# A change to a kernel

A Trainium2 kernel in Tile for eight cores. Each change is traced through the code before it is run; then its result is given, and at the end why.

## The inputs

From the reference program:

~~~python
kernel_name = 'mk_vit_tower_d1_tok_img256_r4_616a53'
~~~

The reference program's inputs, by name, type and shape, before any split over the cores:

~~~text
x: bfloat16 [32, 64, 64, 1]
L0_tok_p_w: bfloat16 [32, 3]
L0_tok_p_b: bfloat16 [32]
L0_tok_fw: bfloat16 [4, 2, 32, 32, 12, 12, 2]
L0_tok_w1_w: bfloat16 [4, 32, 32]
L0_tok_w1_b: bfloat16 [4, 32]
L0_tok_w2_w: bfloat16 [4, 32, 32]
L0_tok_w2_b: bfloat16 [4, 32]
L0_tok_q1_w: bfloat16 [4, 32]
L0_tok_q1_b: bfloat16 [4]
L0_tok_q2_w: bfloat16 [1, 4]
L0_tok_q2_b: bfloat16 [1]
L0_attn_Wq: bfloat16 [64, 512]
L0_attn_bq: bfloat16 [512]
L0_attn_Wk: bfloat16 [64, 512]
L0_attn_bk: bfloat16 [512]
L0_attn_Wv: bfloat16 [64, 512]
L0_attn_bv: bfloat16 [512]
L0_attn_Wu: bfloat16 [512, 64]
L0_attn_bu: bfloat16 [64]
L0_ffn_Wq_pk: bfloat16 [64, 512]
L0_ffn_pk_keys: bfloat16 [2, 64, 8, 32]
L0_ffn_Wq: bfloat16 [64, 512]
L0_ffn_keys_table: bfloat16 [32768, 64]
L0_ffn_values_table: bfloat16 [32768, 64]
L0_ffn_Wo: bfloat16 [512, 64]
~~~

## The kernel

This version passes the check below.

~~~python
import ml_dtypes
import numpy as np
import concourse.bass as bass
from concourse import mybir
F = mybir.ActivationFunctionType
OP = mybir.AluOpType
AX = mybir.AxisListType
BF = mybir.dt.bfloat16
HF = mybir.dt.float16
FP = mybir.dt.float32
def input_shard_spec():
    return {"x": (("core_a", "core_b", "hbm"), None, None, None)}
def V(t, p0, pn, off, dims):
    b = t[p0:p0 + pn]
    return bass.AP(b.tensor, b.offset + off, [list(b.ap[0])] + [list(d) for d in dims])
def _dft():
    n = np.arange(64)
    th = 2 * np.pi / 64
    kx = np.r_[0:12, 52:64]
    ky = np.arange(12)
    cyy, syy = np.cos(th * np.outer(n, ky)) / 8, np.sin(th * np.outer(n, ky)) / 8
    cxx, sxx = np.cos(th * np.outer(n, kx)) / 8, np.sin(th * np.outer(n, kx)) / 8
    wy = np.where(ky == 0, 1.0, 2.0)
    FY = np.zeros((2, 64, 2, 12, 2))
    for o in range(2):
        FY[o, :, o, :, 0] = cyy
        FY[o, :, o, :, 1] = -syy
    FY = FY.reshape(128, 48)
    IX = np.zeros((12, 2, 2, 2, 2, 2, 64))
    for h in range(2):
        for b in range(2):
            C, S = cxx[:, h * 12:h * 12 + 12].T, sxx[:, h * 12:h * 12 + 12].T
            IX[:, h, b, 0, 0, b] = C
            IX[:, h, b, 1, 0, b] = -S
            IX[:, h, b, 0, 1, b] = S
            IX[:, h, b, 1, 1, b] = C
    IX = np.concatenate([IX.reshape(96, 256), np.zeros((1, 256))])
    IX[96, :128] = 0.125
    IY = np.zeros((2, 16, 4, 2, 4, 32))
    FN = np.zeros((4, 32, 2, 4, 12, 2))
    for o in range(4):
        for u in range(2):
            IY[0, :12, o, u, o] = (cyy.T * wy[:, None])[:, 32 * u:32 * u + 32]
            IY[1, :12, o, u, o] = (-syy.T * wy[:, None])[:, 32 * u:32 * u + 32]
            FN[o, :, u, o, :, 0] = cyy[32 * u:32 * u + 32]
            FN[o, :, u, o, :, 1] = -syy[32 * u:32 * u + 32]
    IY = IY.reshape(128, 256)
    FN = FN.reshape(128, 192)
    FX = np.zeros((2, 64, 2, 2, 12, 2, 2))
    for h in range(2):
        for b in range(2):
            C, S = cxx[:, h * 12:h * 12 + 12], sxx[:, h * 12:h * 12 + 12]
            FX[b, :, 0, h, :, b, 0] = C
            FX[b, :, 0, h, :, b, 1] = -S
            FX[b, :, 1, h, :, b, 0] = S
            FX[b, :, 1, h, :, b, 1] = C
    FX = FX.reshape(128, 192)
    lin = np.linspace(0.0, 1.0, 64).astype(np.float32).astype(np.float64)
    gx = np.broadcast_to(lin[:, None], (64, 64))
    gy = gx.T
    CG = np.zeros((4, 32, 2, 3, 12, 2, 2))
    for s, g in ((1, gx), (2, gy), (3, np.ones((64, 64)))):
        z = np.fft.fft2(g, norm="ortho")
        for h in range(2):
            for a in range(3):
                for j in range(4):
                    zz = z[kx[h * 12:h * 12 + 12], 4 * a + j]
                    CG[j, s, h, a, :, :, 0] = zz.real[:, None]
                    CG[j, s, h, a, :, :, 1] = zz.imag[:, None]
    CG = CG.reshape(128, 288)
    I128 = np.eye(128)
    D32 = np.tile(np.eye(32), (4, 1))
    SO = np.zeros((32, 4, 4, 32))
    for o in range(4):
        SO[:, o, o] = 1.0
    SO = SO.reshape(128, 128)
    LG = np.repeat(np.eye(32), 4, axis=0)
    return dict(FY=FY, IX=IX, IY=IY, FX=FX, CG=CG, I128=I128, D32=D32, FN=FN, SO=SO, LG=LG)
def _pack16():
    d = _dft()
    cols, off, o = [], {}, 0
    for k in ("I128", "FY", "FX", "CG", "IX", "IY", "FN", "D32", "SO", "LG"):
        m = np.zeros((128, d[k].shape[1]), np.float16)
        m[:d[k].shape[0]] = d[k].astype(np.float16)
        off[k] = o
        o += m.shape[1]
        cols.append(m)
    return np.ascontiguousarray(np.concatenate(cols, 1)), off
def _pack32():
    lin = np.linspace(0.0, 1.0, 64).astype(np.float32)
    i = np.tile(np.arange(64), 2)
    m = np.zeros((128, 128 + 64 + 3), np.float32)
    m[:, :128] = np.eye(128)
    m[:, 128:192] = lin[None]
    m[:, 192] = lin[i]
    m[:, 193] = (i > 0)
    m[:, 194] = -1.0 * (np.arange(128) % 64 >= 48)
    return m
def _packb():
    i = np.tile(np.arange(64), 2)[:, None]
    j = np.arange(64)[None]
    m = np.zeros((128, 256), np.float32)
    m[:, :64] = np.where(j >= i, -1e30, 0.0)
    m[:, 64:128] = np.where(j <= i, 0.0, -1e30)
    m[:, 128:] = np.eye(128)
    return m
def _packsel():
    m = np.zeros((2, 2, 8, 8, 2, 64), np.float32)
    for b in range(2):
        for p in range(8):
            m[:, b, p, p, b] = 1.0
    return m.reshape(32, 1024).astype(ml_dtypes.bfloat16)
def kernel(tc, ins, outs):
    _body(tc, ins, outs, None)
def _body(tc, ins, outs, dbg):
    from contextlib import ExitStack
    nc = tc.nc
    out = outs[0]
    PSUM = bass.MemoryType.PSUM
    p16, O16 = _pack16()
    c16_d = nc.inline_tensor(p16, name="c16")
    c32_d = nc.inline_tensor(_pack32(), name="c32")
    cb_d = nc.inline_tensor(_packb(), name="cbf")
    sel_d = nc.inline_tensor(_packsel(), name="sel")
    mm = nc.tensor.matmul
    def tap(name, ap):
        if dbg is not None and name in dbg:
            nc.gpsimd.dma_start(out=dbg[name], in_=ap)
    EG = mybir.EngineType
    def after(eng):
        for i in reversed(nc.cur_bb.bb.instructions):
            if i.engine == eng and "DMA" not in type(i).__name__:
                return tc.issue_after(i)
        raise RuntimeError("no instruction")
    flip = [0]
    def evac(out_, in_, eng=None):
        if eng is None:
            flip[0] ^= 1
            eng = "a" if flip[0] else "v"
        if eng == "a":
            nc.scalar.copy(out_, in_)
        elif eng == "v":
            nc.vector.tensor_copy(out_, in_)
        else:
            nc.gpsimd.tensor_copy(out_, in_)
    es = ExitStack()
    with es:
        cst = es.enter_context(tc.tile_pool(name="cst", bufs=1))
        tokes = es.enter_context(ExitStack())
        fwp = tokes.enter_context(tc.tile_pool(name="fwp", bufs=2))
        tk = tokes.enter_context(tc.tile_pool(name="tk", bufs=1))
        xs = cst.tile([128, 2, 64], BF, name="xs")
        c16 = cst.tile([128, p16.shape[1]], HF, name="c16t")
        c32 = cst.tile([128, 195], FP, name="c32t")
        cb = cst.tile([128, 256], BF, name="cbt")
        pcat = tk.tile([32, 32], BF, name="pcat")
        w1n = tk.tile([128, 32], BF, name="w1n")
        w2n = tk.tile([128, 32], BF, name="w2n")
        w2k = tk.tile([32, 4, 32], BF, name="w2k")
        q1T = tk.tile([32, 4], BF, name="q1T")
        b1r = tk.tile([128, 4, 32], BF, name="b1r")
        b2r = tk.tile([64, 4], BF, name="b2r")
        b2s = tk.tile([64, 4], FP, name="b2s")
        bsum = tk.tile([32, 5], BF, name="bsum")
        qbc = cst.tile([128, 9], BF, name="qbc")
        fws = []
        def load_fw(l, mid=None):
            t = fwp.tile([128, 9216], BF, name="fw", tag="fw")
            for h in range(2):
                src = ins["L0_tok_fw"][l, h].rearrange("i o x y c -> i (o x y c)")
                nc.sync.dma_start(out=t[64 * h:64 * h + 32, :], in_=src)
                if mid and h == 0:
                    mid()
                nc.sync.dma_start(out=t[64 * h + 32:64 * h + 64, 0:9215], in_=src[:, 1:9216])
            fws.append(t)
        nc.vector.memset(pcat[:], 0.0)
        nc.sync.dma_start(out=xs[:], in_=ins["x"][:, :, :, :].rearrange("(bp b2) x y c -> (b2 x) bp (y c)", bp=2))
        with nc.allow_non_contiguous_dma(reason="tiny"):
            nc.scalar.dma_start(out=pcat[:, 0:3], in_=ins["L0_tok_p_w"][:, :])
            nc.scalar.dma_start(out=pcat[:, 3:4], in_=ins["L0_tok_p_b"][:].rearrange("(p o) -> p o", o=1))
        def early():
            nc.sync.dma_start(out=c16[:], in_=c16_d[:, :])
            nc.sync.dma_start(out=w1n[:], in_=ins["L0_tok_w1_w"].rearrange("l o i -> (l o) i"))
            nc.sync.dma_start(out=w2n[:], in_=ins["L0_tok_w2_w"].rearrange("l o i -> (l o) i"))
        load_fw(0, early)
        nc.scalar.preload_act_table(F.Exp)
        with nc.allow_non_contiguous_dma(reason="tiny"):
            nc.gpsimd.dma_start(out=b1r[96:97, :, :], in_=ins["L0_tok_w1_b"].rearrange("(u l) o -> u l o", u=1))
            for g in range(2):
                nc.gpsimd.dma_start(out=b2r[32 * g:32 * g + 32, :], in_=ins["L0_tok_w2_b"].rearrange("l o -> o l"))
            nc.gpsimd.dma_start(out=w2k[:], in_=ins["L0_tok_w2_w"].rearrange("l o i -> o l i"))
            nc.gpsimd.dma_start(out=q1T[:], in_=ins["L0_tok_q1_w"].rearrange("m i -> i m"))
        nc.gpsimd.dma_start(out=c32[:], in_=c32_d[:, :])
        nc.gpsimd.dma_start(out=cb[:], in_=cb_d[:, :])
        with nc.allow_non_contiguous_dma(reason="tiny"):
            nc.gpsimd.dma_start(out=bsum[:, 0:4], in_=ins["L0_tok_w2_b"].rearrange("l o -> o l"))
            nc.gpsimd.dma_start(out=bsum[:, 4:5], in_=ins["L0_tok_p_b"][:].rearrange("(p o) -> p o", o=1))
            nc.gpsimd.dma_start(out=qbc[:, 0:4], in_=ins["L0_tok_q1_b"][:].partition_broadcast(128))
            nc.gpsimd.dma_start(out=qbc[:, 4:8], in_=ins["L0_tok_q2_w"].rearrange("u m -> (u m)").partition_broadcast(128))
            nc.gpsimd.dma_start(out=qbc[:, 8:9], in_=ins["L0_tok_q2_b"][:].partition_broadcast(128))
        load_fw(1)
        o_ = lambda k, w, p0=0, pn=128, e=0: c16[p0:p0 + pn, O16[k] + e:O16[k] + e + w]
        I16 = o_("I128", 128)
        I32 = c32[:, 0:128]
        Ib = cb[:, 128:256]
        wqkv = cst.tile([65, 3, 512], BF, name="wqkv")
        wu = cst.tile([128, 4, 64], BF, name="wu")
        bu = cst.tile([1, 64], BF, name="bu")
        wpk = cst.tile([64, 8, 2, 32], BF, name="wpk")
        wfq = cst.tile([64, 512], BF, name="wfq")
        wo = cst.tile([128, 4, 64], BF, name="wo")
        kn = cst.tile([64, 2, 256], BF, name="kn")
        def load_weights():
            for i, n in enumerate("qkv"):
                nc.sync.dma_start(out=wqkv[0:64, i, :], in_=ins["L0_attn_W" + n][:, :])
                nc.sync.dma_start(out=wqkv[64:65, i, :], in_=ins["L0_attn_b" + n][:].rearrange("(u e) -> u e", u=1))
            nc.sync.dma_start(out=wu[:], in_=ins["L0_attn_Wu"].rearrange("(k p) e -> p k e", p=128))
            nc.sync.dma_start(out=bu[:], in_=ins["L0_attn_bu"][:].rearrange("(u e) -> u e", u=1))
            for p in range(2):
                nc.sync.dma_start(out=wpk[:, :, p, :], in_=ins["L0_ffn_Wq_pk"][:, p * 256:p * 256 + 256].rearrange("e (h d) -> e h d", h=8))
            nc.sync.dma_start(out=wfq[:], in_=ins["L0_ffn_Wq"][:, :])
            nc.sync.dma_start(out=wo[:], in_=ins["L0_ffn_Wo"].rearrange("(k p) e -> p k e", p=128))
            nc.sync.dma_start(out=kn[:], in_=ins["L0_ffn_pk_keys"].rearrange("p k h d -> k p (h d)"))
        ones = cst.tile([1, 128], BF, name="ones")
        nc.gpsimd.memset(ones[:], 1.0)
        zt = cst.tile([128, 256], HF, name="zt")
        nc.gpsimd.memset(zt[:], 0.0)
        mhalf = cst.tile([128, 2], FP, name="mhalf")
        nc.gpsimd.memset(mhalf[:], -0.5)
        tabA = cst.tile([128, 6, 2, 32, 64], BF, name="tabA")
        K0s = cst.tile([128, 2, 64], BF, name="K0s")
        K0P = cst.tile([128, 2, 2, 128], BF, name="K0P")
        K1X = cst.tile([128, 2, 16, 64], BF, name="K1X")
        KB = cst.tile([64, 8, 2, 64], BF, name="KB")
        KP = cst.tile([128, 8, 8, 128], BF, name="KP")
        KS = cst.tile([128, 8, 2, 128], BF, name="KS")
        Q = [cst.tile([128, 256], HF, name="Q%d" % h) for h in range(8)]
        def load_tab(t, h, hs):
            for i, n in enumerate(("keys", "values")):
                for b in range(2):
                    src = ins["L0_ffn_%s_table" % n][h * 4096:(h + 1) * 4096, :].rearrange(
                        "(i b k) d -> b i (k d)", b=2, k=32)[b]
                    nc.sync.dma_start(out=V(t, 64 * b, 64, (hs * 2 + i) * 2048, [[1, 2048]]), in_=src)
        def prep_keys():
            nc.gpsimd.memset(KB[:], 0.0)
            nc.gpsimd.memset(K0P[:], 0.0)
            nc.gpsimd.memset(KS[32:64], 0.0)
            nc.gpsimd.tensor_copy(V(KS, 32, 32, 0, [[64, 32], [1, 32]]), V(c16, 32, 32, O16["D32"], [[0, 32], [1, 32]]))
            nc.gpsimd.memset(KS[64:66], 0.0)
            nc.gpsimd.memset(V(KS, 64, 2, 32, [[64, 32], [1, 32]]), 1.0)
            for p in range(2):
                for hg in range(2):
                    ps = bank()
                    mm(ps[:, 0:64], lhsT=kn[:, p, hg * 128:hg * 128 + 128], rhs=I16[0:64, 0:64], start=True, stop=True)
                    if p == 0:
                        evac(K0s[:, hg], ps[:, 0:64], "v")
                        for c in range(2):
                            for hl in range(2):
                                nc.gpsimd.tensor_copy(V(K0P, 0, 128, hg * 256 + c * 128 + 32 + hl * 16, [[64, 2], [8, 2], [1, 8]]),
                                                      V(K0s, 0, 128, hg * 64 + c * 8, [[16, 2], [32, 2], [1, 8]]))
                    else:
                        evac(K1X[:, hg, 0], ps[:, 0:64], "v")
                        nc.gpsimd.tensor_copy(K1X[:, hg, 1:16], V(K1X, 0, 128, hg * 1024, [[0, 15], [1, 64]]))
            for hh in range(4):
                hs = slice(32 * hh, 32 * hh + 32)
                for g in range(2):
                    nc.sync.dma_start(out=V(KP, 64 * g, 32, hh * 1024, [[4096, 2], [1, 1024]]), in_=K1X[hs].rearrange("d g r i -> d g (r i)"))
                nc.sync.dma_start(out=V(KB, 0, 32, hh * 128, [[512, 2], [1, 64]]), in_=K0s[hs])
                nc.sync.dma_start(out=V(KB, 32, 32, hh * 128 + 64, [[512, 2], [1, 64]]), in_=K1X[hs, :, 0, :])
                nc.sync.dma_start(out=V(KS, 0, 32, hh * 256, [[1024, 2], [1, 256]]), in_=K0P[hs].rearrange("d g c m -> d g (c m)"))
        H = tk.tile([128, 3, 12, 4, 2, 4, 2], HF, name="H")
        X1 = tk.tile([128, 2, 8, 16, 4], HF, name="X1")
        Y = tk.tile([128, 2, 2, 12, 32], HF, name="Y")
        nc.vector.memset(Y[:], 0.0)
        W1B = tk.tile([128, 4, 4, 32], BF, name="W1B")
        WE = tk.tile([128, 4, 32], BF, name="WE")
        WEN = tk.tile([128, 4, 32], BF, name="WEN")
        w2p = tk.tile([128, 4, 32], BF, name="w2p")
        w1p = tk.tile([128, 4, 32], BF, name="w1p")
        coef = tk.tile([128, 4, 8, 4], FP, name="coef")
        BASE = tk.tile([128, 2, 4, 64], FP, name="BASE")
        BS = tk.tile([128, 2, 2, 4, 64], HF, name="BS")
        pq = tokes.enter_context(tc.tile_pool(name="pq", bufs=1, space=PSUM))
        pp = tokes.enter_context(tc.tile_pool(name="pp", bufs=7, space=PSUM))
        bank = lambda: pp.tile([128, 512], FP, name="pb", tag="pb")
        ps = bank()
        xh = tk.tile([128, 128], HF, name="xh")
        nc.vector.tensor_copy(xh[:], xs[:].rearrange("p a b -> p (a b)"))
        mm(ps[:, 0:128], lhsT=xh[:], rhs=I16, start=True, stop=True)
        xT = tk.tile([128, 128], HF, name="xT")
        evac(xT[:], ps[:, 0:128], "a")
        ps = bank()
        mm(ps[:, 0:48], lhsT=xT[:], rhs=o_("FY", 48), start=True, stop=True)
        evac(Y[:, :, :, :, 0], ps[:, 0:48].rearrange("p (b k c) -> p b c k", b=2, k=12), "a")
        nc.vector.memset(H[:], 0.0)
        nc.vector.memset(W1B[:], 0.0)
        nc.vector.memset(X1[:], 0.0)
        ps = bank()
        pc4 = tk.tile([32, 4, 32], BF, name="pc4")
        nc.vector.tensor_copy(pc4[:], V(pcat, 0, 32, 0, [[0, 4], [1, 32]]))
        mm(ps[:, 0:32], lhsT=pc4[:].rearrange("p j i -> p (j i)"), rhs=I16[0:32, 0:32], start=True, stop=True)
        evac(WE[:, 3, :], ps[:, 0:32], "v")
        nc.vector.tensor_copy(w2p[:], V(w2n, 0, 128, 0, [[0, 4], [1, 32]]))
        nc.vector.tensor_copy(w1p[:], V(w1n, 0, 128, 0, [[0, 4], [1, 32]]))
        ps = bank()
        mm(ps[:, 0:128], lhsT=w2p[:].rearrange("p j i -> p (j i)"), rhs=I16, start=True, stop=True)
        evac(WE[:, 0:3, :], ps[:, 0:96].rearrange("p (l i) -> p l i", l=3), "v")
        nc.vector.tensor_scalar(WEN[:], WE[:], -1.0, None, op0=OP.mult)
        ps = bank()
        mm(ps[:, 0:128], lhsT=w1p[:].rearrange("p j i -> p (j i)"), rhs=I16, start=True, stop=True)
        for j in range(4):
            evac(W1B[32 * j:32 * j + 32, :, j, :], ps[32 * j:32 * j + 32, 0:128].rearrange("p (l o) -> p l o", l=4), "v")
        def stepD(first):
            Z = tk.tile([128, 2, 3, 12, 4, 2], HF, name="Z", tag="Z", bufs=2)
            for bp in range(2):
                ps = bank()
                for a in range(3):
                    for ci in range(2):
                        mm(V(ps, 0, 128, a * 48, [[144, 2], [1, 48]]),
                           lhsT=V(Y, 0, 128, bp * 768 + ci * 384 + a * 128, [[1, 128]]),
                           rhs=o_("FX", 96, e=96 * ci), start=(ci == 0), stop=(ci == 1))
                zo = V(Z, 0, 128, bp * 4, [[8, 72], [1, 4]])
                if first:
                    nc.vector.tensor_tensor(zo, ps[:, 0:288].rearrange("p (n k) -> p n k", k=4),
                                            o_("CG", 288).rearrange("p (n k) -> p n k", k=4), op=OP.add)
                else:
                    evac(zo, ps[:, 0:288].rearrange("p (n k) -> p n k", k=4))
            return Z
        def stepE(Z, idx, first):
            for j in range(4):
                ps = bank()
                if not first:
                    for h in range(1, 2):
                        mm(ps[64 * h:64 * h + 64, 0:288], lhsT=I16[64 * h:64 * h + 64, 64 * h:64 * h + 64],
                           rhs=V(H, 64 * h, 64, h * 8 + j * 16, [[64, 36], [1, 8]]),
                           start=True, stop=False, tile_position=(64 * h, 64 * h))
                pj = slice(32 * j, 32 * j + 32)
                for h in range(2):
                    g0, g1 = 64 * h, 64 * h + 32
                    st = first or h == 0
                    mm(ps[g0:g0 + 32, 0:288], lhsT=WE[pj, idx, :], rhs=V(Z, 32 * j, 32, h * 288, [[1, 288]]),
                       start=st, stop=True, tile_position=(32 * j, g0))
                    mm(V(ps, g1, 32, 0, [[2, 144]]), lhsT=WEN[pj, idx, :], rhs=V(Z, 32 * j, 32, h * 288 + 1, [[2, 144]]),
                       start=st, stop=st, tile_position=(32 * j, g1))
                    mm(V(ps, g1, 32, 1, [[2, 144]]), lhsT=WE[pj, idx, :], rhs=V(Z, 32 * j, 32, h * 288, [[2, 144]]),
                       start=st, stop=True, tile_position=(32 * j, g1))
                for h in range(2):
                    Hv = V(H, 64 * h, 64, h * 8 + j * 16, [[64, 36], [1, 8]])
                    pv = ps[64 * h:64 * h + 64, 0:288].rearrange("p (n k) -> p n k", k=8)
                    if h == 0 and not first:
                        nc.vector.tensor_tensor(Hv, pv, Hv, op=OP.add)
                    else:
                        evac(Hv, pv, "va"[h])
        Z = stepD(True)
        stepE(Z, 3, True)
        tap("H0", H[:])
        def qcoef():
            ps = bank()
            mm(ps[:, 0:4], lhsT=w2k[:].rearrange("o l i -> o (l i)"), rhs=q1T[:], start=True, stop=True)
            cc_ = tk.tile([128, 4], FP, name="cc_")
            evac(cc_[:], ps[:, 0:4], "v")
            ce = tk.tile([128, 32, 4], HF, name="ce")
            nc.vector.tensor_tensor(ce[:], V(c16, 0, 128, O16["LG"], [[1, 32], [0, 4]]), V(cc_, 0, 128, 0, [[0, 32], [1, 4]]), op=OP.mult)
            ps = bank()
            mm(ps[:, 0:128], lhsT=o_("SO", 128), rhs=ce[:].rearrange("p a m -> p (a m)"), start=True, stop=True)
            evac(coef[:], ps[:, 0:128].rearrange("p (l s m) -> p l s m", l=4, s=8), "v")
        qf = cst.tile([128, 9], FP, name="qf")
        def base():
            bs1 = tk.tile([32, 1], FP, name="bs1")
            nc.vector.tensor_reduce(bs1[:], bsum[:], axis=AX.X, op=OP.add)
            bs2 = tk.tile([32, 2], BF, name="bs2")
            nc.vector.tensor_copy(bs2[:, 0:1], bs1[:])
            nc.vector.tensor_tensor(bs2[:, 1:2], bs1[:], bs2[:, 0:1], op=OP.subtract)
            ps = bank()
            for k in range(3):
                mm(ps[:, 4 * k:4 * k + 4], lhsT=V(pcat, 0, 32, k, [[0, 128]]), rhs=q1T[:], start=True, stop=True)
            mm(ps[:, 12:16], lhsT=V(bs2, 0, 32, 0, [[0, 128]]), rhs=q1T[:], start=True, stop=False)
            mm(ps[:, 12:16], lhsT=V(bs2, 0, 32, 1, [[0, 128]]), rhs=q1T[:], start=False, stop=True)
            cA = tk.tile([128, 16], FP, name="cA")
            evac(cA[:], ps[:, 0:16], "v")
            nc.vector.tensor_copy(qf[:], qbc[:])
            nc.vector.tensor_tensor(cA[:, 12:16], cA[:, 12:16], qf[:, 0:4], op=OP.add)
            cx = tk.tile([128, 4], FP, name="cx")
            nc.vector.scalar_tensor_tensor(cx[:], cA[:, 4:8], c32[:, 192:193], cA[:, 12:16], op0=OP.mult, op1=OP.add)
            for m in range(4):
                t = tk.tile([128, 64], FP, name="bt", tag="bt", bufs=2)
                nc.vector.tensor_scalar(t[:], c32[:, 128:192], cA[:, 8 + m:9 + m], cx[:, m:m + 1], op0=OP.mult, op1=OP.add)
                for bp in range(2):
                    nc.vector.scalar_tensor_tensor(BASE[:, bp, m, :], xs[:, bp, :], cA[:, m:m + 1], t[:], op0=OP.mult, op1=OP.add)
            nc.gpsimd.tensor_copy(BS[:, 0], BASE[:])
            nc.gpsimd.tensor_tensor(BS[:, 1], BASE[:], BS[:, 0], op=OP.subtract)
        with after(EG.DVE):
            qcoef()
        qacc = pq.tile([128, 2, 256], FP, name="qacc")
        with after(EG.PE):
            mm(qacc[:].rearrange("p a b -> p (a b)"), lhsT=I16, rhs=V(zt, 0, 128, 0, [[0, 2], [1, 256]]), start=True, stop=False)
        qrs, rrs = [], []
        def qmm(l):
            for og in range(8):
                for bp in range(2):
                    for half in range(2):
                        mm(qacc[:, bp, half * 128:half * 128 + 128], lhsT=rrs[l][:, bp, half, og, :],
                           rhs=qrs[l][:, og].rearrange("p m y -> p (m y)"), start=False, stop=False)
        nc.gpsimd.tensor_scalar(b2s[:], b2r[:], 64.0, None, op0=OP.mult)
        for l in range(4):
            nc.gpsimd.tensor_scalar(V(X1, 96, 1, 0, [[512, 2], [64, 8], [1, 4]]), V(b1r, 96, 1, l * 32, [[0, 2], [4, 8], [1, 4]]),
                                    64.0, None, op0=OP.mult)
            QR = tk.tile([128, 8, 4, 32], HF, name="QR", tag="QR", bufs=2)
            nc.gpsimd.tensor_tensor(QR[:].rearrange("p a m y -> p (a m) y"),
                                    V(c16, 0, 128, O16["D32"], [[0, 32], [1, 32]]),
                                    V(coef, 0, 128, l * 32, [[1, 32], [0, 32]]), op=OP.mult)
            qrs.append(QR)
            W = fws[l]
            G = tk.tile([128, 2, 36, 2, 4], HF, name="G", tag="G", bufs=2)
            for k, (q0, qn) in enumerate(((0, 32), (32, 4))):
                ps = bank()
                for q in range(q0, q0 + qn):
                    a, x = divmod(q, 12)
                    for j in range(4):
                        mm(ps[32 * j:32 * j + 32, (q - q0) * 16:(q - q0) * 16 + 16],
                           lhsT=V(W, 0, 128, x * 24 + a * 8 + j * 2, [[288, 32]]),
                           rhs=V(H, 0, 128, q * 64 + j * 16, [[1, 16]]), start=True, stop=True, tile_position=(0, 32 * j))
                for bp in range(2):
                    evac(G[:, bp, q0:q0 + qn].rearrange("p q h k -> p (q h) k"), V(ps, 0, 128, bp * 4, [[8, 2 * qn], [1, 4]]), "av"[bp])
            if l == 0:
                load_weights()
            if l + 2 < 4:
                load_fw(l + 2)
            if l == 1:
                for g in range(2):
                    nc.sync.dma_start(out=KP[64 * g + 32:64 * g + 64, :, :, :].rearrange("r h p i -> r h (p i)"),
                                      in_=bass.AP(sel_d, 0, [[1024, 32], [0, 8], [1, 1024]]))
            if l >= 2:
                for h in range(3):
                    load_tab(tabA, (l - 2) * 3 + h, (l - 2) * 3 + h)
            if l == 2:
                with after(EG.DVE):
                    prep_keys()
            if l < 3:
                for g in range(2):
                    hd = V(H, 32 * g, 32, g, [[2, 4]])
                    nc.gpsimd.tensor_scalar(hd, hd, b2s[32 * g:32 * g + 32, l:l + 1], None, op0=OP.add)
            for bp in range(2):
                ps = bank()
                for a in range(3):
                    mm(ps[0:96, 128 * a:128 * a + 128], lhsT=V(G, 0, 128, bp * 288 + a * 96, [[1, 96]]),
                       rhs=W1B[:, l].rearrange("p j o -> p (j o)"), start=True, stop=True)
                evac(X1[0:96, bp, :, 0:12, :], ps[0:96, 0:384].rearrange("p (k g o) -> p g k o", k=12, g=8), "av"[bp])
            T = tk.tile([128, 2, 8, 128], HF, name="T", tag="T", bufs=1)
            for bp in range(2):
                for oq in range(2):
                    ps = bank()
                    for o in range(4):
                        og = oq * 4 + o
                        for c in range(2):
                            mm(ps[64 * c:64 * c + 64, o * 128:o * 128 + 128],
                               lhsT=X1[:, bp, og].rearrange("p k o -> p (k o)"),
                               rhs=o_("IX", 128, e=128 * c), start=True, stop=True, tile_position=(0, 64 * c))
                    evac(T[:, bp, oq * 4:oq * 4 + 4, :], ps[:].rearrange("p (o x) -> p o x", o=4), "av"[oq])
            Rr = tk.tile([128, 2, 2, 8, 128], HF, name="R", tag="R", bufs=2)
            rrs.append(Rr)
            for bp in range(2):
                for oq in range(2):
                    for half in range(2):
                        ps = bank()
                        mm(ps[:], lhsT=o_("IY", 128, e=128 * half), rhs=T[:, bp, oq * 4:oq * 4 + 4, :].rearrange("p o x -> p (o x)"),
                           start=True, stop=True)
                        ro = Rr[:, bp, half, oq * 4:oq * 4 + 4, :].rearrange("p o x -> p (o x)")
                        if half == 0:
                            nc.scalar.activation(ro, ps[:], F.Relu)
                        else:
                            nc.vector.tensor_scalar(ro, ps[:], 0.0, None, op0=OP.max)
            if l == 0:
                tap("R0", Rr[:])
            if l < 3:
                for bp in range(2):
                    for oq in range(2):
                        ps = bank()
                        for o in range(4):
                            for half in range(2):
                                mm(ps[:, o * 96:o * 96 + 96], lhsT=Rr[:, bp, half, oq * 4 + o, :], rhs=o_("FN", 96, e=96 * half),
                                   start=(half == 0), stop=(half == 1))
                        evac(Y[:, bp, :, :, oq * 16:oq * 16 + 16], V(ps, 0, 128, 0, [[1, 2], [2, 12], [24, 16]]))
                Z = stepD(False)
                stepE(Z, l, False)
                if l == 0:
                    tap("H1", H[:])
            if l > 0:
                qmm(l - 1)
            if l == 3:
                for bp in range(2):
                    for half in range(2):
                        for v in range(2):
                            mm(qacc[:, bp, half * 128:half * 128 + 128], lhsT=I16,
                               rhs=V(BS, 0, 128, v * 512 + bp * 256 + half * 32, [[64, 4], [1, 32]]), start=False, stop=False)
            if l == 1:
                with after(EG.DVE):
                    base()
        qmm(3)
        mm(qacc[:].rearrange("p a b -> p (a b)"), lhsT=I16, rhs=V(zt, 0, 128, 0, [[0, 2], [1, 256]]), start=False, stop=True)
        h0 = cst.tile([128, 2, 64], FP, name="h0")
        hm = cst.tile([128, 4, 2, 64], FP, name="hm")
        for bp in range(2):
            nc.scalar.activation(hm[:, :, bp, :].rearrange("p m (h y) -> p h m y", h=2),
                                 qacc[:, bp, :].rearrange("p (h m y) -> p h m y", m=4, h=2), F.Relu)
        nc.vector.tensor_scalar(h0[:], hm[:, 0], qf[:, 4:5], qf[:, 8:9], op0=OP.mult, op1=OP.add)
        for m in range(1, 4):
            nc.vector.scalar_tensor_tensor(h0[:], hm[:, m], qf[:, 4 + m:5 + m], h0[:], op0=OP.mult, op1=OP.add)
        for b in range(2):
            tap("h0%d" % b, h0[:, b, :])
        tokes.close()
        def layernorm(src, nT):
            ag = sm.tile([128, 2, 2], FP, name="ag", tag="ag")
            for bp in range(2):
                st = sm.tile([128, 6], FP, name="st", tag="st")
                nc.vector.bn_stats(st[:], src[:, bp, :])
                nc.vector.bn_aggr(ag[:, bp, :], st[:])
            rs = sm.tile([128, 2], FP, name="rs", tag="rs")
            ve = sm.tile([128, 2], FP, name="ve", tag="ve")
            nc.vector.tensor_scalar(ve[:], ag[:, :, 1], 1e-5, None, op0=OP.add)
            nc.gpsimd.tensor_tensor(rs[:], ve[:], mhalf[:], op=OP.pow)
            for bp in range(2):
                nn = sm.tile([128, 64], HF, name="nn", tag="nn")
                nc.vector.tensor_scalar(nn[:], src[:, bp, :], ag[:, bp, 0:1], rs[:, bp:bp + 1], op0=OP.subtract, op1=OP.mult)
                ps = pm.tile([128, 512], FP, name="pm", tag="pm")
                mm(ps[0:64, 0:128], lhsT=nn[:], rhs=I16, start=True, stop=True)
                evac(nT[0:64, bp * 128:bp * 128 + 128], ps[0:64, 0:128], "av"[bp])
        h2 = cst.tile([128, 2, 64], FP, name="h2")
        with tc.tile_pool(name="sm", bufs=2) as sm, tc.tile_pool(name="at", bufs=1) as at, \
                tc.tile_pool(name="pm", bufs=4, space=PSUM) as pm, \
                tc.tile_pool(name="psc", bufs=2, space=PSUM) as psc:
            pbank = lambda: pm.tile([128, 512], FP, name="pm", tag="pm")
            nT = at.tile([65, 256], HF, name="nT")
            nc.gpsimd.memset(nT[64:65, :], 1.0)
            layernorm(h0, nT)
            qk = at.tile([128, 2, 4, 256], HF, name="qk")
            for hp in range(0, 4, 2):
                for i in range(2):
                    ps = pbank()
                    for u in range(2):
                        mm(ps[:, u * 256:u * 256 + 256], lhsT=wqkv[:, i, (hp + u) * 128:(hp + u + 1) * 128], rhs=nT[:], start=True, stop=True)
                    qo = qk[:, i, hp:hp + 2, :].rearrange("p a b -> p (a b)")
                    if i == 0:
                        nc.scalar.mul(qo, ps[:], 0.125)
                    else:
                        evac(qo, ps[:], "v")
            vv = at.tile([128, 2, 512], HF, name="vv")
            sps = []
            for bp in range(2):
                sp = psc.tile([128, 2, 512], FP, name="sp", tag="sp")
                for v in range(2):
                    mm(sp[:, v, 0:256], lhsT=Ib, rhs=V(cb, 0, 128, 0, [[0, 4], [1, 64]]), start=True, stop=False)
                for h in range(8):
                    r = 64 * (h % 2)
                    for b2 in range(2):
                        tsl = slice(bp * 128 + b2 * 64, bp * 128 + b2 * 64 + 64)
                        mm(sp[64 * b2:64 * b2 + 64, h % 2, (h // 2) * 64:(h // 2) * 64 + 64], lhsT=qk[r:r + 64, 0, h // 2, tsl],
                           rhs=qk[r:r + 64, 1, h // 2, tsl], start=False, stop=(h >= 6), tile_position=(r, 64 * b2))
                sps.append(sp)
            ebs, pts = [], {}
            for bp in range(2):
                for v in range(2):
                    mx = sm.tile([128, 4], FP, name="mx", tag="mx", bufs=4)
                    nc.vector.tensor_reduce(mx[:], sps[bp][:, v, 0:256].rearrange("p (h j) -> p h j", h=4), axis=AX.X, op=OP.max, negate=True)
                    eb = sm.tile([128, 4, 64], HF, name="eb", tag="eb", bufs=4)
                    for k in range(4):
                        nc.scalar.activation(eb[:, k, :], sps[bp][:, v, k * 64:k * 64 + 64], F.Exp, bias=mx[:, k:k + 1])
                    ebs.append(eb)
            for bp in range(2):
                ps = pbank()
                mm(ps[:], lhsT=nT[:, bp * 128:bp * 128 + 128], rhs=wqkv[:, 2, :], start=True, stop=True)
                evac(vv[:, bp, :], ps[:], "va"[bp])
            for bp in range(2):
                for v in range(2):
                    eb = ebs[bp * 2 + v]
                    sv = sm.tile([128, 4], FP, name="sv", tag="sv", bufs=4)
                    nc.vector.tensor_reduce(sv[:], eb[:], axis=AX.X, op=OP.add)
                    rv = sm.tile([128, 4], FP, name="rv", tag="rv", bufs=4)
                    nc.vector.reciprocal(rv[:], sv[:])
                    pb = sm.tile([128, 4, 64], HF, name="pbt", tag="pbt", bufs=4)
                    nc.vector.scalar_tensor_tensor(pb[:], eb[:], c32[:, 193:194], V(rv, 0, 128, 0, [[1, 4], [0, 64]]), op0=OP.mult, op1=OP.mult)
                    tp = pbank()
                    for k in range(4):
                        for b2 in range(2):
                            r = 64 * b2
                            mm(tp[r:r + 64, k * 64:k * 64 + 64], lhsT=pb[r:r + 64, k, :], rhs=I16[r:r + 64, r:r + 64],
                               start=True, stop=True, tile_position=(r, r))
                    pt = sm.tile([128, 4, 64], HF, name="pt", tag="pt", bufs=4)
                    evac(pt[:].rearrange("p h i -> p (h i)"), tp[:, 0:256], "a")
                    pts[bp, v] = pt
            OT = at.tile([128, 4, 256], HF, name="OT")
            for bp in range(2):
                op_ = psc.tile([128, 2, 512], FP, name="sp", tag="sp")
                for v in range(2):
                    c = 64 * v
                    for k in range(4):
                        for b2 in range(2):
                            r = 64 * b2
                            mm(op_[c:c + 64, b2, k * 64:k * 64 + 64], lhsT=vv[r:r + 64, bp, (2 * k + v) * 64:(2 * k + v) * 64 + 64],
                               rhs=pts[bp, v][r:r + 64, k, :], start=True, stop=True, tile_position=(r, c))
                for b2 in range(2):
                    evac(OT[:, :, bp * 128 + b2 * 64:bp * 128 + b2 * 64 + 64], op_[:, b2, 0:256].rearrange("p (k t) -> p k t", k=4), "av"[b2])
                fp = pbank()
                mm(fp[:, 0:64], lhsT=ones[:], rhs=bu[:], start=True, stop=False)
                for k in range(4):
                    mm(fp[:, 0:64], lhsT=OT[:, k, bp * 128:bp * 128 + 128], rhs=wu[:, k, :], start=False, stop=(k == 3))
                nc.vector.tensor_tensor(h2[:, bp, :], fp[:, 0:64], h0[:, bp, :], op=OP.add)
            for b in range(2):
                tap("h2%d" % b, h2[:, b, :])
        res = cst.tile([128, 2, 64], BF, name="res")
        with tc.tile_pool(name="sm2", bufs=2) as sm, tc.tile_pool(name="ff", bufs=1) as ff, \
                tc.tile_pool(name="pu", bufs=2, space=PSUM) as pu, tc.tile_pool(name="pk", bufs=1, space=PSUM) as pk, \
                tc.tile_pool(name="pm3", bufs=2, space=PSUM) as pm, tc.tile_pool(name="pt3", bufs=1, space=PSUM) as ptk:
            abank = lambda: pm.tile([128, 512], FP, name="pm", tag="pm")
            tbank = lambda: ptk.tile([128, 512], FP, name="pt", tag="pt")
            n2T = ff.tile([64, 256], HF, name="n2T")
            q2 = ff.tile([64, 8, 256], HF, name="q2")
            tabB = ff.tile([128, 2, 2, 32, 64], BF, name="tabB")
            for h in range(2):
                load_tab(tabB, 6 + h, h)
            QM = [ff.tile([128, 2, 256], HF, name="QM%d" % h) for h in range(8)]
            rz = [ff.tile([128, 2], FP, name="rz%d" % h) for h in range(8)]
            C2 = [ff.tile([128, 2, 2], HF, name="C2%d" % h) for h in range(8)]
            OT = [ff.tile([128, 256], HF, name="OT2%d" % k) for k in range(4)]
            ORD = {EG.PE, EG.Activation, EG.DVE, EG.Pool}
            RECT = [(0, 1, 16), (1, 1, 8), (2, 2, 5), (4, 4, 3), (8, 8, 1)]
            clk = [-100]
            AB, TB = [-200, -200], [-200]
            def grab(B):
                while True:
                    for i, t in enumerate(B):
                        if t <= clk[0]:
                            B[i] = 10 ** 9
                            return i
                    yield 1
            def qproj(h, eng):
                ps = pu.tile([128, 1024], FP, name="up", tag="up")
                for u in range(2):
                    mm(ps[0:64, u * 256:u * 256 + 256], lhsT=wpk[:, h + u].rearrange("e p d -> e (p d)"), rhs=n2T[:], start=True, stop=True)
                for u in range(2):
                    evac(Q[h + u][0:64, :], ps[0:64, u * 256:u * 256 + 256], eng[u])
            def q2proj(h):
                for v in range(0, 4, 2):
                    ps = pu.tile([128, 1024], FP, name="up", tag="up")
                    for u in range(2):
                        mm(ps[0:64, u * 256:u * 256 + 256], lhsT=wfq[:, (h + v + u) * 64:(h + v + u) * 64 + 64], rhs=n2T[:], start=True, stop=True)
                    nc.scalar.mul(q2[0:64, h + v:h + v + 2, :].rearrange("p a b -> p (a b)"), ps[0:64, 0:512], 0.125)
            def topk(h, eng, d1=4, d2=4, d3=1):
                tb = yield from grab(TB)
                ps = tbank()
                for bp in range(2):
                    mm(ps[:, bp * 128:bp * 128 + 128], lhsT=Q[h][0:64, bp * 128:bp * 128 + 128],
                       rhs=KB[:, h].rearrange("p a b -> p (a b)"), start=True, stop=True)
                yield 1
                A = sm.tile([128, 2, 2, 16], FP, name="A", tag="A")
                for w in range(2):
                    ss = [ps[:, w * 128 + p * 64:w * 128 + p * 64 + 64] for p in range(2)]
                    ts = [sm.tile([128, 64], FP, name="tt", tag="tt", bufs=4) for p in range(2)]
                    for p in range(2):
                        nc.vector.max(A[:, w, p, 0:8], ss[p])
                    for p in range(2):
                        nc.vector.match_replace(ts[p][:], A[:, w, p, 0:8], ss[p], -3e38)
                    for p in range(2):
                        nc.vector.max(A[:, w, p, 8:16], ts[p][:])
                    if w == 0:
                        yield 1
                TB[tb] = clk[0] + 1
                Cd = sm.tile([128, 2, 54], FP, name="Cd", tag="Cd")
                o = 0
                for (r0, rn, sn) in RECT:
                    eng.tensor_tensor(V(Cd, 0, 128, o, [[54, 2], [sn, rn], [1, sn]]),
                                            V(A, 0, 128, r0, [[32, 2], [1, rn], [0, sn]]),
                                            V(A, 0, 128, 16, [[32, 2], [0, rn], [1, sn]]), op=OP.add)
                    o += rn * sn
                yield d1
                Vt = sm.tile([128, 2, 16], FP, name="Vt", tag="Vt")
                ts = [sm.tile([128, 54], FP, name="t2", tag="t2", bufs=4) for w in range(2)]
                for w in range(2):
                    nc.vector.max(Vt[:, w, 0:8], Cd[:, w, :])
                for w in range(2):
                    nc.vector.match_replace(ts[w][:], Vt[:, w, 0:8], Cd[:, w, :], -3e38)
                for w in range(2):
                    nc.vector.max(Vt[:, w, 8:16], ts[w][:])
                c = sm.tile([128, 2], FP, name="c", tag="c")
                nc.vector.scalar_tensor_tensor(c[:], Vt[:, :, 0], -60.0, Vt[:, :, 15], op0=OP.add, op1=OP.max)
                eng.tensor_scalar(c[:], c[:], -1.0, -0.0015, op0=OP.mult, op1=OP.add)
                cs = C2[h]
                eng.tensor_copy(cs[:, :, 0], c[:])
                eng.tensor_tensor(cs[:, :, 1], c[:], cs[:, :, 0], op=OP.subtract)
                ez = sm.tile([128, 2, 16], FP, name="ez", tag="ez")
                eng.tensor_tensor(ez[:], Vt[:], V(c, 0, 128, 0, [[1, 2], [0, 16]]), op=OP.add)
                yield d2
                nc.scalar.activation(ez[:], ez[:], F.Exp)
                tb = yield from grab(TB)
                ct = tbank()
                for bp in range(2):
                    mm(ct[64:66, bp * 128:bp * 128 + 128], lhsT=C2[h][:, bp, :], rhs=I16, start=True, stop=True, tile_position=(0, 64))
                yield d3
                evac(Q[h][64:66, :], ct[64:66, 0:256], "a")
                TB[tb] = clk[0] + 1
                yield d3
                ab = yield from grab(AB)
                sp = abank()
                for c_ in range(2):
                    mm(sp[:, c_ * 256:c_ * 256 + 256], lhsT=KS[0:66, h, c_, :], rhs=Q[h][0:66, :], start=True, stop=True)
                yield d3
                hi = sm.tile([128, 512], HF, name="hi", tag="hi")
                evac(hi[:], sp[:], "a")
                yield d3
                nc.vector.scalar_tensor_tensor(QM[h][:].rearrange("p c t -> p (c t)"), hi[:], c32[:, 194:195], sp[:], op0=OP.mult, op1=OP.add)
                AB[ab] = clk[0] + 1
                z = sm.tile([128, 2], FP, name="z", tag="z")
                nc.vector.tensor_reduce(z[:], ez[:], axis=AX.X, op=OP.add)
                nc.vector.reciprocal(rz[h][:], z[:])
            def attend(h, kv):
                kvs = sm.tile([128, 2, 128], HF, name="kvs", tag="kvs", bufs=4)
                for bp in range(2):
                    if h == 7 and bp == 1:
                        nc.vector.tensor_scalar(kvs[:, bp, :], kv[:, bp * 128:bp * 128 + 128], rz[h][:, bp:bp + 1], None, op0=OP.mult)
                    else:
                        nc.scalar.mul(kvs[:, bp, :], kv[:, bp * 128:bp * 128 + 128], rz[h][:, bp:bp + 1])
                if h == 0:
                    tap("kv0", kvs[:].rearrange("p a b -> p (a b)"))
                yield 1 if h > 5 else 2
                ab = yield from grab(AB)
                ps = abank()
                for bp in range(2):
                    mm(ps[0:64, bp * 128:bp * 128 + 128], lhsT=kvs[:, bp, 0:64], rhs=I16, start=True, stop=True)
                yield 1
                ks = sm.tile([64, 256], HF, name="ks", tag="ks")
                evac(ks[:], ps[0:64, 0:256], "a")
                AB[ab] = clk[0] + 1
                yield 1 if h > 5 else 2
                ab = yield from grab(AB)
                sp = abank()
                mm(sp[:, 0:128], lhsT=Ib, rhs=V(cb, 0, 128, 64, [[0, 2], [1, 64]]), start=True, stop=False)
                for bp in range(2):
                    for b2 in range(2):
                        tsl = slice(bp * 128 + b2 * 64, bp * 128 + b2 * 64 + 64)
                        mm(sp[64 * b2:64 * b2 + 64, bp * 64:bp * 64 + 64], lhsT=q2[:, h, tsl], rhs=ks[:, tsl],
                           start=False, stop=(bp == 1), tile_position=(0, 64 * b2))
                yield 1
                mx = sm.tile([128, 2], FP, name="mx", tag="mx")
                nc.vector.tensor_reduce(mx[:], sp[:, 0:128].rearrange("p (a j) -> p a j", a=2), axis=AX.X, op=OP.max, negate=True)
                yield 1
                eb = sm.tile([128, 2, 64], FP, name="eb", tag="eb")
                sv = sm.tile([128, 2], FP, name="sv", tag="sv")
                for bp in range(2):
                    nc.scalar.activation(eb[:, bp, :], sp[:, bp * 64:bp * 64 + 64], F.Exp, bias=mx[:, bp:bp + 1], accum_out=sv[:, bp:bp + 1])
                AB[ab] = clk[0] + 1
                yield 1
                rv = sm.tile([128, 2], FP, name="rv", tag="rv")
                nc.vector.reciprocal(rv[:], sv[:])
                pb = sm.tile([128, 2, 64], HF, name="pbt", tag="pbt")
                (nc.vector if h == 7 else nc.gpsimd).tensor_tensor(pb[:], eb[:], V(rv, 0, 128, 0, [[1, 2], [0, 64]]), op=OP.mult)
                yield 1 if h > 5 else 3
                ab = yield from grab(AB)
                tp = abank()
                for bp in range(2):
                    for b2 in range(2):
                        r = 64 * b2
                        mm(tp[r:r + 64, bp * 64:bp * 64 + 64], lhsT=pb[r:r + 64, bp, :], rhs=I16[r:r + 64, r:r + 64],
                           start=True, stop=True, tile_position=(r, r))
                yield 1
                pt = sm.tile([128, 2, 64], HF, name="pt", tag="pt")
                evac(pt[:].rearrange("p h i -> p (h i)"), tp[:, 0:128], "a")
                AB[ab] = clk[0] + 1
                yield 1 if h > 5 else 2
                c = 64 * (h % 2)
                for b2 in range(2):
                    r = 64 * b2
                    ab = yield from grab(AB)
                    op = abank()
                    for bp in range(2):
                        mm(op[c:c + 64, bp * 64:bp * 64 + 64], lhsT=kvs[r:r + 64, bp, 64:128], rhs=pt[r:r + 64, bp, :],
                           start=True, stop=True, tile_position=(r, c))
                    yield 1
                    evac(OT[h // 2][c:c + 64, :].rearrange("p (a b t) -> p b a t", a=2, b=2)[:, b2],
                         op[c:c + 64, 0:128].rearrange("p (a t) -> p a t", a=2), "av"[b2])
                    AB[ab] = clk[0] + 1
                    if b2 == 0:
                        yield 1
            live = []
            def spawn(g, now, d=0):
                live.append([now + d, g])
            def tick(now):
                clk[0] = now
                for it in list(live):
                    while it[0] <= now:
                        try:
                            it[0] = max(now, it[0]) + next(it[1])
                        except StopIteration:
                            live.remove(it)
                            break
            def drain():
                t = 10 ** 6
                while live:
                    tick(t)
                    t += 1
            def late(f, *a):
                f(*a)
                return
                yield
            layernorm(h2, n2T)
            qproj(0, "aa")
            for _ in topk(0, nc.vector):
                clk[0] += 1
            t1 = topk(1, nc.gpsimd, 1, 1)
            for _ in range(3):
                clk[0] += 1
                next(t1)
            for h in range(2, 8, 2):
                qproj(h, "aa")
            q2proj(0)
            q2proj(4)
            spawn(t1, -1)
            for h in range(6):
                spawn(topk(h + 2, nc.gpsimd, *((3, 3) if h else (3, 2))), h * 8 - 2 if h else 0)
            pend = []
            kvt = [None]
            def accum(now, h, n, Wt):
                if n == 0:
                    kvt[0] = pk.tile([128, 512], FP, name="kv", tag="kv")
                    mm(kvt[0][:, 0:256], lhsT=I16, rhs=zt[:], start=True, stop=False)
                kv = kvt[0]
                tab, hs = (tabA, h) if h < 6 else (tabB, h - 6)
                for u in range(4):
                    kt = (u // 2) * 16 + (n // 4) * 8 + 2 * (n % 4) + u % 2
                    for bp in range(2):
                        mm(kv[:, bp * 128:bp * 128 + 128], lhsT=Wt[:, u * 256 + bp * 128:u * 256 + bp * 128 + 128],
                           rhs=V(tab, 0, 128, hs * 4096 + kt * 64, [[2048, 2], [1, 64]]), start=False, stop=(n == 7 and u == 3 and bp == 1))
                if n == 7:
                    spawn(attend(h, kv), now)
            hold = [0]
            def flow(now, lag, most=2):
                k = 0
                while len(pend) > lag and now >= hold[0] and k < most:
                    n = pend[0][1]
                    accum(now, *pend.pop(0))
                    k += 1
                    if n == 7:
                        hold[0] = now + 2
                        break
            POOLN = (1, 4, 6)
            DL, LAG = 2, 5
            raw = []
            def gate(h, n, E):
                M = ff.tile([128, 1024], BF, name="M", tag="M", bufs=4)
                nc.vector.tensor_scalar(M[:], E[:], 1.0, None, op0=OP.is_ge)
                Wt = ff.tile([128, 1024], BF, name="Wt", tag="Wt", bufs=LAG + 4)
                (nc.gpsimd if n in POOLN and (h, n) != (7, 6) else nc.vector).tensor_tensor(Wt[:], E[:], M[:], op=OP.mult)
                pend.append((h, n, Wt))
            with tc.manual_schedule(engines=ORD):
                for h in range(8):
                    for n in range(8):
                        now = h * 8 + n
                        E = ff.tile([128, 1024], BF, name="E", tag="E", bufs=8)
                        up = pu.tile([128, 1024], FP, name="up", tag="up")
                        for w in range(2):
                            for g in range(2):
                                mm(up[:, g * 512 + w * 256:g * 512 + w * 256 + 256], lhsT=KP[64 * g:64 * g + 64, h, 2 * (n % 4) + w, :],
                                   rhs=QM[h][64 * g:64 * g + 64, n // 4, :], start=True, stop=True, tile_position=(64 * g, 0))
                        nc.scalar.activation(E[:], up[:], F.Exp)
                        raw.append((h, n, E))
                        if len(raw) > DL:
                            gate(*raw.pop(0))
                        flow(now, LAG)
                        tick(now)
                now = 64
                while raw:
                    gate(*raw.pop(0))
                while pend:
                    flow(now, 0, 1)
                    tick(now)
                    now += 1
                drain()
            for bp in range(2):
                fp = abank()
                for k in range(4):
                    mm(fp[:, 0:64], lhsT=OT[k][:, bp * 128:bp * 128 + 128], rhs=wo[:, k, :], start=(k == 0), stop=(k == 3))
                nc.vector.tensor_tensor(res[:, bp, :], fp[:, 0:64], h2[:, bp, :], op=OP.add)
        ov = out[:, :, :].rearrange("(r bp b2) x y -> (b2 x) r bp y", bp=2, b2=2)
        if dbg is not None:
            nc.sync.dma_start(out=out[0:4].rearrange("(bp b2) x y -> (b2 x) bp y", bp=2), in_=res[:])
            return
        every = cst.tile([128, 8, 128], BF, name="every")
        mine = res[:].rearrange("p a b -> p (a b)")
        with tc.collective(replica_groups=[list(range(8))], shared_outs=[every[:]], sems=1) as cc:
            (recv,) = cc.sems
            cc.remote_dma_broadcast_einops(every[:], mine, remote_sem=recv, repeat="R p f -> S p R f")
            cc.wait_inc(recv, 16, acquire=[every[:]])
        for bp in range(2):
            nc.sync.dma_start(out=ov[:, :, bp, :], in_=every[:, :, bp * 64:bp * 64 + 64])
~~~

## The check

Each version is built for the chip and then run in the instruction-level simulator with its race detector on. The run must end, and the outputs must be finite and agree with the reference within bounds. A version can fail by a data race, a semaphore race, a deadlock, NaN or inf, wrong values, a read of memory that it has not written, or a refusal by the build. The simulator fills memory that was never written with NaN and refuses most reads of bytes that still belong to an earlier tile. Tile gives a tile its slot at its first write; tiles of one tag take their slots in the order in which the code first writes them, while other ready work may be reordered; a deadlock over slots is found when the kernel is built.

## Change 1, to the kernel above

~~~diff
--- before.py
+++ after.py
@@ -802,18 +802,25 @@
                 return
                 yield
             layernorm(h2, n2T)
-            qproj(0, "aa")
-            for _ in topk(0, nc.vector):
-                clk[0] += 1
-            t1 = topk(1, nc.gpsimd, 1, 1)
-            for _ in range(3):
-                clk[0] += 1
-                next(t1)
-            for h in range(2, 8, 2):
-                qproj(h, "aa")
-            q2proj(0)
-            q2proj(4)
-            spawn(t1, -1)
+            def pre():
+                def step(g):
+                    clk[0] += 1
+                    next(g, None)
+                qproj(0, "av")
+                g0, g1 = topk(0, nc.vector), topk(1, nc.gpsimd, 1, 1)
+                step(g0)
+                for h in range(2, 8, 2):
+                    qproj(h, "aa")
+                q2proj(0)
+                q2proj(4)
+                for _ in range(6):
+                    step(g0)
+                step(g1)
+                step(g0)
+                step(g1)
+                step(g0)
+                step(g0)
+                spawn(g1, -1)
             for h in range(6):
                 spawn(topk(h + 2, nc.gpsimd, *((3, 3) if h else (3, 2))), h * 8 - 2 if h else 0)
             pend = []
@@ -851,6 +858,7 @@
                 (nc.gpsimd if n in POOLN and (h, n) != (7, 6) else nc.vector).tensor_tensor(Wt[:], E[:], M[:], op=OP.mult)
                 pend.append((h, n, Wt))
             with tc.manual_schedule(engines=ORD):
+                pre()
                 for h in range(8):
                     for n in range(8):
                         now = h * 8 + n
~~~

### Trace

1. Hunks.
   - Hunk one replaces the straight-line prologue (`qproj(0, "aa")`, all of `topk(0)`, three `next(t1)`, the other projections, `spawn(t1, -1)`) by a function `pre()`. It interleaves `topk(0)` and `topk(1)` through `step`. It touches `clk`, `TB`, `AB`, tags `up` (2 slots), `pt` (1), `pm` (2), `A`, `tt`, `Cd`, and tiles `Q`, `q2`, `QM0`, `rz0`, `C20`, `C21`. Evacuation of `Q[1]` moves to VectorE ("av").
   - The `spawn(topk(h + 2 ...))` loop is unaltered, but now runs before `pre()`; its entries therefore precede `g1` in `live`.
   - Hunk two calls `pre()` as the first statement inside `tc.manual_schedule(engines=ORD)`.

2. Names first. `pre` is defined after `spawn`, `qproj`, `q2proj`, `topk`, and is called after `gate`; all exist. `next(g, None)` swallows the end of a generator, so a surplus step does nothing. `qproj(0, "av")` makes `Q[1][0:64]` a `nc.vector.tensor_copy` from PSUM fp32 to SBUF fp16, a legal VectorE read and an SBUF write.

3. How many steps does `topk` need? Its yields are: after the first `mm` pair (1), after w=0 (2), `d1` after `Cd` (3), `d2` after `ez` (4), `d3` after the `ct` matmuls (5), after `evac(Q[h][64:66...` (6), after the `sp` matmuls (7), after `hi` (8). The ninth call writes `QM[h]` and `rz[h]` and ends. A failed `grab` adds one yield each.

4. `g0` by hand; `clk` starts at -100, `TB=[-200]`, `AB=[-200,-200]`.
   - clk -99: TB granted, matmuls.
   - The three projections and both `q2proj` follow, each taking a `up` tile and evacuating it before the second next one needs the slot.
   - clk -98: w=0. clk -97: w=1, `TB=-96`, `Cd`. clk -96: `Vt`, `C2`. clk -95: exp, TB granted since -96 <= -95, `ct`. clk -94: evac, `TB=-93`. clk -93: AB granted, `sp` matmuls.
   - That is 1 + 6 = 7 calls.
   - `step(g1)` at clk -92: TB granted, since -93 <= -92; `topk(1)` matmuls (call 1 of g1).
   - `step(g0)` at -91: `hi` (call 8). `step(g1)` at -90: w=0 (call 2 of g1). `step(g0)` at -89: `QM[0]`, `rz[0]`, generator ends. `step(g0)` at -88: already ended, nothing.
   So `QM[0]` is complete before the first gate matmul, and the last step is spent on a finished generator.

5. Can the one `pt` slot lock under fixed program order? The order of first writes is g0's `ps`, g0's `ct`, g1's `ps`. The readers of each (VectorE max / match_replace, then the ScalarE evac) come in program order before the next tile's first matmul. No cycle there. The two `pm` slots are taken by `layernorm` and then by one `sp`, whose readers follow. This closes.

6. `g1` leaves `pre()` having made two calls. The old code made three (`for _ in range(3)`), which included w=1, the `TB` release and `Cd`. Does the lost call matter? `QM[1]` is first read in the loop at h=1, n=0, now=8: `rhs=QM[h][64 * g:64 * g + 64, n // 4, :]`, and that matmul is emitted before `tick(8)` in the same trip. So `QM[1]` must be written by `tick(7)`.

7. Old timing as the measure: tick 0 `Vt`; tick 1 exp, grab refused because `topk(2)` took TB at tick 0; tick 2 refused, with `topk(2)` releasing at `TB=3`; tick 3 `ct`; 4 evac; 5 `sp`; 6 `hi`; 7 `QM[1]`. It ended exactly at the deadline, with zero slack.

8. New timing. Step 1 misordered `live`: `spawn(g1, -1)` sits in `pre()`, called later than the `for h in range(6)` spawn loop only if that loop precedes the call. It does, since the call is in hunk two. So `live` holds `topk(2)` first (due at 0), the others later, and `g1` last (due at -1). At the end of `pre()`, `TB[0]` is 10**9, held by `g1`, which has not run w=1.
   - tick 0: `topk(2)` grab refused, due 1. `g1`: w=1, `TB=1`, `Cd`, `yield d1` with d1=1, due max(0,-1)+1 = 1.
   - tick 1: `topk(2)` finds 1 <= 1, takes TB, matmuls. `g1`: `Vt`, `C2[1]`, `ez`, due 2.
   - tick 2: `topk(2)` w=0. `g1`: exp, grab refused, due 3.
   - tick 3: `topk(2)` w=1, `TB=4`, due 6. `g1`: 4 <= 3 is false, refused, due 4.
   - tick 4: `g1` takes TB, `ct` matmuls, due 5.
   - tick 5: evac `Q[1][64:66]`, due 6.
   - tick 6: AB is free (-88 and -200; `attend(0)` is not spawned yet), `sp` matmuls, due 7.
   - tick 7: `hi`, due 8.
   - tick 8: `nc.vector.scalar_tensor_tensor(QM[h][:]...` for h=1.
   With `g1` first in `live` the outcome is the same: tick 3 is refused on 10**9 and tick 4 is granted.

9. Could anything let `g1` go sooner? `while it[0] <= now` runs once per tick because every yield is at least 1. The only `tick` calls before that read are 0 to 7. So at now=8 the four matmuls of n=0 are emitted with `QM[1]` unwritten.

10. What does the machine do with that? `QM1` is a fresh tile of pool `ff`, with `name="QM%d" % h` as its own tag and one buffer. Nothing writes it before; the one writer is the topk line. Tile derives dependencies from the order of accesses in the code, so the later write is ordered after the read, not before. So no reordering moves the write ahead. Because a tile gets its slot at its first write, the reader has no tile contents at all: never-written bytes, or bytes left from an earlier pool.

11. Remaining places. n=1 of h=1 comes after `tick(8)`, so only the four matmuls of n=0 read too early. For h=2: `topk(2)` takes TB at tick 1, is due at 6 and 8, and needs `QM[2]` by tick 15; it has room: exp and `ct` at 8 at the earliest, `QM` at 12 if the grabs are free. `rz[1]` is read only by `attend(1)`, long after.

12. Weighing. The prologue's slots and operands hold. One fault is certain on every schedule: the matmul of h=1, n=0 reads `QM[1]`, whose only write is emitted at `tick(8)` after it. The forecast is a refusal as a read of unwritten memory, whether raised while Tile places the tile or in the simulator. A build error over the slotless tile or a slot deadlock is the less likely label.

Verdict before the run: it reads memory that it has not written, or goes out of bounds (chance of passing: 4 in 100).

### Result

The version read memory that it had not written, or went out of bounds.

~~~text
concourse.bass_interp.WorkerFailure: Worker process crashed during simulation: 1 (exit code 1), 2 (exit code 1), 3 (exit code 1), 4 (exit code 1), 5 (exit code 1), 6 (exit code 1), 7 (exit code 1), 8 (exit code 1)
Worker 1 raised RuntimeError: Attempt to read data for sbuf tensor QM1_2068 (id: 137) accessed memory that's potentially conflicting with
- fw_789 (line 168, id: 73)
(The other workers' errors are in this exception's `raised`, and on stderr.)
~~~

## Trying a fix

Steps 6, 8 and 10 found this fault: the refused `QM1_2068` is the unwritten `QM[1]`, and `fw_789` names the earlier pool's bytes beneath it. The repair gives `g1` its third call in `pre()`, using the surplus last `step(g0)` of step 4.

~~~diff
--- before.py
+++ after.py
@@ -820,5 +820,5 @@
                 step(g1)
                 step(g0)
-                step(g0)
+                step(g1)
                 spawn(g1, -1)
             for h in range(6):
~~~

`g0` still gets its nine calls. `g1` now does w=1 and `Cd` at clk -88 and releases `TB`. It makes `Vt` at tick 0, waits while `topk(2)` holds `TB`, takes it at tick 3 and writes `QM[1]` at tick 7, before now=8. `live` order changes no grant. The slack is zero, and an ordering fault in `pre()` under the manual schedule could have been hidden; each holder's last read precedes the next first write, so this weighs little. Chance of passing: 88 in 100.

The patched version passed the check.

The pass confirms that a third `g1` call inside `pre()`, in place of the surplus `step(g0)`, is enough; the tick counts themselves were not printed, and the patched version was not run on a chip. The patch cures the fault and adds no ordering beyond the old deadline. It gives up only a call that did nothing; the interleaving stays. By the code, a further `step(g1)` beside the surplus call would serve too.

## Why change 1 failed

The deciding rules are the order in which the code emits the read and the write, and the simulator's refusal of a read of bytes that still belong to an earlier tile, the latter as the check describes. In the passing kernel the third `next(t1)` protected these lines: it released `TB` before tick 0, which put the write at tick 7, the last possible.

By the code a chip would multiply stale bytes, so it would be harmed (not run).

The trace in hindsight. The forecast was right, for the right cause. Steps 6 and 8 decided it: the lost third call and the tick count ending at 8 recount correctly, as do the old timing in step 7 and the clock values in step 4. The surplus call that step 4 noted is the one that the patched version gives to `g1`.

Three statements are false, and none changes the verdict. Step 1 lists `C21` among the tiles `pre()` touches, but `C2[1]` is written by `topk(1)`'s fourth call, and `pre()` makes only two; step 8 rightly puts that write at tick 1. Step 4 gives each `q2proj` one `up` tile, but each takes two, in turn, and the slots still close. The third is in step 8, "Step 1 misordered `live`". Step 1 had said the entries "precede `g1` in `live`", which is the order step 8 then uses.

The result settles step 10's alternative: the bytes counted as another tile's, `fw`.

To carry over. When a change moves a step of a generator that shares a one-entry resource with others, recount tick by tick who holds that resource and whether each tile's write is still emitted before its first read, above all where the old schedule had no slack.
